# A change to a kernel

A Trainium2 kernel in raw Bass. Each change is traced through the code before it is run; then its result is given, and at the end why.

## The inputs

From the reference program:

~~~python
kernel_name = 'mk_prb_d1_jaxref_r8_335738'
_drawn_inputs = setup_inputs
def setup_inputs(seed: int=0):
    np.random.seed(seed)
    _w = jnp.asarray
    def _L0_attn_setup():
        import jax, jax.numpy as jnp
        import numpy as np
        B, T = (4, 256)
        D_MODEL = 128
        N_HEADS = 8
        HEAD_DIM = 32
        KV_LRANK = 64
        def _orthogonalize_per_head(w):
            chunks = w.reshape(N_HEADS, HEAD_DIM, D_MODEL)
            def ns(m):
                A = m @ m.T
                Bm = 1.5 * jnp.eye(HEAD_DIM, dtype=m.dtype) - 0.5 * A
                return Bm @ m
            return jax.vmap(ns)(chunks).reshape(w.shape)
        key = jax.random.key(seed)
        ks = jax.random.split(key, 6)
        def lin(k, out_dim, in_dim):
            bound = 1.0 / np.sqrt(in_dim)
            return jax.random.uniform(k, (out_dim, in_dim), jnp.float32, -bound, bound)
        Wq = _orthogonalize_per_head(lin(ks[0], N_HEADS * HEAD_DIM, D_MODEL))
        return {'x': jax.random.normal(ks[1], (B, T, D_MODEL), jnp.float32), 'Wq': Wq, 'Wkv_down': lin(ks[2], KV_LRANK, D_MODEL), 'Wk_up': lin(ks[3], N_HEADS * HEAD_DIM, KV_LRANK), 'Wv_up': lin(ks[4], N_HEADS * HEAD_DIM, KV_LRANK), 'Wo': lin(ks[5], D_MODEL, N_HEADS * HEAD_DIM)}
    _L0_attn_in = _L0_attn_setup()
    def _L0_ffn_setup():
        import jax, jax.numpy as jnp
        import numpy as np
        B, T, D, F, E = (4, 256, 128, 512, 8)
        key = jax.random.key(seed)
        k = jax.random.split(key, 7)
        x = jax.random.normal(k[0], (B, T, D), dtype=jnp.float32)
        wr = jax.random.normal(k[1], (D,), dtype=jnp.float32)
        br = jnp.zeros((), dtype=jnp.float32)
        W1 = jax.random.normal(k[2], (E, D, F), dtype=jnp.float32) * 0.02
        b1 = jnp.zeros((E, F), dtype=jnp.float32)
        W2 = jax.random.normal(k[3], (E, F, D), dtype=jnp.float32) * 0.02
        b2 = jnp.zeros((E, D), dtype=jnp.float32)
        return {'x': x, 'wr': wr, 'br': br, 'W1': W1, 'b1': b1, 'W2': W2, 'b2': b2}
    _L0_ffn_in = _L0_ffn_setup()
    _d = {'L0_attn_x': _L0_attn_in['x'], 'L0_attn_Wq': _L0_attn_in['Wq'], 'L0_attn_Wkv_down': _L0_attn_in['Wkv_down'], 'L0_attn_Wk_up': _L0_attn_in['Wk_up'], 'L0_attn_Wv_up': _L0_attn_in['Wv_up'], 'L0_attn_Wo': _L0_attn_in['Wo'], 'L0_ffn_wr': _L0_ffn_in['wr'], 'L0_ffn_br': _L0_ffn_in['br'], 'L0_ffn_W1': _L0_ffn_in['W1'], 'L0_ffn_b1': _L0_ffn_in['b1'], 'L0_ffn_W2': _L0_ffn_in['W2'], 'L0_ffn_b2': _L0_ffn_in['b2']}
    _x0 = _d['L0_attn_x']
    _d['L0_attn_x'] = jax.random.normal(jax.random.fold_in(jax.random.key(seed), 1), (32, 256, 128), dtype=_x0.dtype)
    del _x0
    return _d
def setup_inputs(seed=0):
    import zlib
    import numpy as np
    out = dict(_drawn_inputs(seed))
    spreads = {'L0_ffn_b1': (0.0, 0.8), 'L0_ffn_b2': (0.0, 0.8)}
    factors = {'L0_attn_Wq': 7.008,
     'L0_attn_Wkv_down': 4.32,
     'L0_attn_Wk_up': 6.992,
     'L0_attn_Wv_up': 4.04,
     'L0_attn_Wo': 4.083,
     'L0_ffn_wr': 6.754,
     'L0_ffn_W1': 8.0,
     'L0_ffn_W2': 8.0}
    for name, (base, spread) in spreads.items():
        noise = np.random.default_rng([zlib.crc32(name.encode()), seed]).standard_normal(out[name].shape)
        drawn = base * np.exp(spread * noise) if base else spread * noise
        out[name] = jnp.asarray(drawn.astype(out[name].dtype))
    for name, factor in factors.items():
        out[name] = (out[name] * factor).astype(out[name].dtype)
    return out
~~~

## The kernel

This version passes the check below. Parts that the changes do not touch are left out, as marked.

~~~python
from contextlib import ExitStack
import concourse.bass as bass
from concourse import mybir
P = 128
F32 = mybir.dt.float32
F16 = mybir.dt.float16
I32 = mybir.dt.int32
ALU = mybir.AluOpType
ACT = mybir.ActivationFunctionType
AX = mybir.AxisListType
WS = 16.0
EPS = 1e-5
def attention_moe_block(nc, x, wqT, wkvd, wkupT, wvupT, woT, wr, br, W1, b1T, W2, b2, out):
    B, T, D = x.shape
    HD = 32
    NH = wqT.shape[1] // HD
    R = wkvd.shape[0]
    E, _, F = W1.shape
    NTOK = B * T
    NC = NTOK // P
    SB = 4 * P
    NSB = NTOK // SB
    HG = 4
    NG = NH // HG
    NU = NSB * NG
# ... lines 26 to 32 stand in the diff
    W1E = 2 * F + 8
    WE = W1E + 2 * F
    SCALE = float(HD) ** -0.5
# ... lines 36 to 39 left out
    xsort = nc.dram_tensor("xsort", (NT * P, D), F32).ap()
    ysort = nc.dram_tensor("ysort", (NT * P, D), F32).ap()
    wsplit = nc.dram_tensor("wsplit", (E, P, WE // 2), F32).ap()
    with ExitStack() as ctx:
        def sb(name, shape, dt):
            return ctx.enter_context(nc.sbuf_tensor(name, shape, dt))
        def sem(name):
            return ctx.enter_context(nc.semaphore(name))
        acc = sb("acc", [P, NC, D], F32)
        xn_all = sb("xn_all", [P, NC, D], F32)
        wf32 = xn_all[:, :, :].rearrange("p c d -> p (c d)")
# ... lines 51 to 53 left out
        stk = sb("stk", [P, 4, 2, HG, SB], F16)
# ... lines 55 to 64 left out
        wk_s = sb("wk_s", [D, 2, NH * HD], F16)
        wv_s = sb("wv_s", [D, 2, NH * HD], F16)
        wo_s = sb("wo_s", [P, NG, D], F32)
# ... lines 68 to 74 stand in the diff
        route = sb("route", [P, 184], F32)
        b2s = sb("b2s", [P, D], F16)
        pos = sb("pos", [P, NC], I32)
        texp = sb("texp", [P, 88], I32)
# ... lines 79 to 86 left out
        wq_f, wkup_f, wvup_f = prob_f[:, 1024:1280], prob_f[0:R, 1280:1536], prob_f[0:R, 1536:1792]
        wkvd_f = prob_f[0:R, 1792:1920]
# ... lines 89 to 92 left out
        lnb = padd_f[:, 384:384 + NC * 6].rearrange("p (s c) -> p s c", c=NC)
        ones16 = padd_f[0:16, 768:768 + SB // 2].bitcast(F16)
        keys, kf, kgt, ef = (padd_f[:, 1024 + 64 * i:1088 + 64 * i] for i in range(4))
# ... lines 96 to 101 stand in the diff
        cum = oT_f[:, 1536:2048].rearrange("p (e c) -> p e c", e=E)
        place = rinv[:, :, :].rearrange("p a t -> p (a t)")
        ct_e, iota_t, tsum = route[:, 0:8], route[:, 8:96], route[:, 96:184]
# ... lines 105 to 109 left out
        cmp = xTh[:, 0:1408].bitcast(F32).rearrange("p (t e) -> p t e", e=E)
# ... lines 111 to 115 left out
        hh = split[:, 0, :, :]
        hl = split[:, 1, :, :]
# ... lines 118 to 123 stand in the diff
        sp_small = sem("sp_small")
        sp_x0 = [sem(f"sp_x0_{i}") for i in range(4)]
        sp_x = [sem(f"sp_x{i}") for i in range(4)]
        sp_zero = sem("sp_zero")
# ... lines 128 to 133 stand in the diff
        act_cast = sem("act_cast")
        dve_set = sem("dve_set")
        pe_fold = sem("pe_fold")
# ... lines 137 to 140 left out
        dve_ln = sem("dve_ln")
# ... lines 142 to 151 left out
        dve_rt = sem("dve_rt")
# ... lines 153 to 155 left out
        pe_v = sem("pe_v")
        act_qh = sem("act_qh")
        act_kh = sem("act_kh")
        dve_ql = sem("dve_ql")
# ... lines 160 to 166 stand in the diff
        act_mT = sem("act_mT")
        sp_mrow = sem("sp_mrow")
# ... lines 169 to 178 left out
        pool_scat = [sem(f"pool_scat{i}") for i in range(2)]
        sp_ld = [sem(f"sp_ld{i}") for i in range(2)]
        sp_st = [sem(f"sp_st{i}") for i in range(2)]
        pe_fT = sem("pe_fT")
        dve_fTh = sem("dve_fTh")
        sp_b1 = sem("sp_b1")
        sp_w1 = [sem(f"sp_w1_{i}") for i in range(NB)]
# ... lines 186 to 195 left out
        def experts_of(first, count, engine):
            return nc.values_load_multi_w_load_instructions(
                texp[0:1, first + 2:first + 2 + count], engines=[engine], min_val=0, max_val=E - 1,
                skip_runtime_bounds_check_because="a count of 0 to 8 experts, limited to 7 on the chip")[1]
# ... lines 200 to 203 left out
        def _(sp):
# ... lines 205 to 210 left out
            def load_x(q):
                sp.dma_start(acc_of(q * NC // 4, NC // 4), rows_of(x_rows, q * NC // 4, NC // 4)).then_inc(sp_x[q], 16)
            load_x(1)
            for dst, src in ((wq_f, wqT), (wkvd_f, wkvd), (wkup_f, wkupT), (wvup_f, wvupT),
# ... lines 215 to 217 left out
                sp.dma_start(dst, src).then_inc(sp_small, 16)
            load_x(2)
            load_x(3)
            def load_weights(e):
# ... lines 222 to 234 stand in the diff
            def load_stack(v, k):
                def part(row, side, src):
                    sp.dma_start(stk[row:row + 32, k % 4, side, :, :], split[:, k % 2, src, :]
                                 ).then_inc(sp_stk[k % 4], 16)
                sp.wait_ge(act_qh, v + 1)
                part(64, 1, 1)
                part(0, 1, 1)
                sp.wait_ge(dve_ql, v + 1)
                part(32, 1, 3)
                sp.wait_ge(act_kh, v + 1)
                part(64, 0, 2)
                part(32, 0, 2)
                sp.wait_ge(dve_kl, v + 1)
                part(0, 0, 0)
            def store_out(s, chunk, row):
# ... lines 250 to 260 stand in the diff
                    s = u - NU // 2 - 2
# ... lines 262 to 283 stand in the diff
                             ).then_inc(sp_ld[g % 2], 16)
            def store_group(g):
                sp.wait_ge(dve_y, 4 * g + 4)
                sp.dma_start(ysort[4 * P * g:4 * P * (g + 1), :].rearrange("(c p) d -> p c d", p=P),
                             ys[:, 4 * (g % 2):4 * (g % 2) + 4, :]).then_inc(sp_st[g % 2], 16)
            def load_w1(t, e):
# ... lines 290 to 339 stand in the diff
            with sp.Fori(NIT // 2 + 1, NIT - 1) as it:
                body(it, 1, False, False)
# ... lines 342 to 344 left out
            sp.wait_ge(sp_out, 16 * NSB)
        @block.gpsimd
        def _(pool):
            c = [0]
            def step(ins):
                c[0] += 1
                ins.then_inc(pool_const, 1)
                pool.wait_ge(pool_const, c[0])
            step(nc.gpsimd.memset(ident[:], 0.0))
            step(nc.gpsimd.affine_select(out=ident[:], in_=ident[:], compare_op=ALU.not_equal, fill=1.0,
                                         base=0, pattern=[[-1, P]], channel_multiplier=1))
            step(nc.gpsimd.tensor_copy(ident16[:], ident[:]))
# ... lines 357 to 363 stand in the diff
            step(nc.gpsimd.iota(iota_ei, pattern=[[1, E]], base=0, channel_multiplier=0))
            step(nc.gpsimd.iota(iota_ti, pattern=[[1, 88]], base=-2, channel_multiplier=0))
            step(nc.gpsimd.tensor_copy(iota_e, iota_ei))
            step(nc.gpsimd.tensor_copy(iota_t, iota_ti))
            def norm(s):
                pool.wait_ge(dve_ln, s // 4 + 1)
                for ch in (4 * s + 2, 4 * s + 3):
                    ins = nc.gpsimd.tensor_scalar(xn_all[:, ch, :], acc[:, ch, :], lnb[:, 3, ch:ch + 1],
                                                  lnb[:, 4, ch:ch + 1], ALU.mult, ALU.add)
                ins.then_inc(pool_xn, 1)
            def weights_low(e):
                pool.wait_ge(act_w, e + 1)
                nc.gpsimd.tensor_tensor(
                    wblk[e % 3][:, :, 1, :], wstage[e % 4].rearrange("p (b n) -> p b n", b=8),
                    wblk[e % 3][:, :, 0, :], ALU.subtract).then_inc(pool_lo, 1)
            def router_weights():
                pool.wait_ge(sp_small, 16 * 10)
# ... lines 381 to 400 left out
            def hidden_low(t, k):
                pool.wait_ge(dve_hh, t + 1)
                nc.gpsimd.tensor_tensor(hl[:, k, :], h32[:, k % 2, :], hh[:, k, :], ALU.subtract).then_inc(pool_hl, 1)
            def hidden_lows():
# ... lines 405 to 413 stand in the diff
                    in_=xn_all[:, j, :], in_offset=None).then_inc(pool_scat[g % 2], 16)
            def gather(s, i):
# ... lines 416 to 418 left out
                nc.gpsimd.indirect_dma_start(
                    out=yg[:, s % 2, i, :], out_offset=None, in_=ysort,
                    in_offset=bass.IndirectOffsetOnAxis(ap=pos[:, j:j + 1], axis=0)
                ).then_inc(pool_g[s % 2], 16)
# ... lines 423 to 429 stand in the diff
                        pool.wait_ge(sp_st[par], 16 * NT // 8)
                done = 0
# ... lines 432 to 448 left out
        def _(act):
            n = [0]
            def cast(dst, src, scale):
                n[0] += 1
                nc.scalar.activation(dst, src, ACT.Copy, scale=scale).then_inc(act_cast, 1)
            def norm(s):
                for ch in (4 * s, 4 * s + 1):
                    ins = nc.scalar.activation(xn_all[:, ch, :], acc[:, ch, :], ACT.Identity,
                                               scale=lnb[:, 3, ch:ch + 1], bias=lnb[:, 4, ch:ch + 1])
                ins.then_inc(act_xn, 1)
            def evac(s):
                act.wait_ge(pe_xT, s + 1)
                nc.scalar.activation(xTh[:, s * SB:(s + 1) * SB], bank[2 + s % 3], ACT.Copy).then_inc(act_xTh, 1)
            def expert_weights(e):
                act.wait_ge(sp_w[e % 4], 32 * (e // 4 + 1))
                if e >= 3:
                    act.wait_ge(sp_ws[e % 3], 32 * (e // 3))
                nc.scalar.activation(wblk[e % 3][:, :, 0, :], wstage[e % 4].rearrange("p (b n) -> p b n", b=8),
                                     ACT.Copy, scale=WS)
                nc.scalar.activation(wstage[e % 4], wstage[e % 4], ACT.Copy, scale=WS).then_inc(act_w, 1)
            def q_high(v, k, b=6):
# ... lines 470 to 473 left out
                nc.scalar.activation(split[:, k % 2, 1, :], bank[b], ACT.Copy,
                                     scale=1.0 / WS).then_inc(act_qh, 1)
            def k_high(v, k, b=7):
# ... lines 477 to 480 left out
                nc.scalar.activation(split[:, k % 2, 2, :], bank[b], ACT.Copy,
                                     scale=1.0 / WS).then_inc(act_kh, 1)
            def root(q):
                cols = slice(q * NC // 4, (q + 1) * NC // 4)
                act.wait_ge(dve_var, q + 1)
                nc.scalar.activation(lnb[:, 2, cols], lnb[:, 1, cols], ACT.Sqrt).then_inc(act_sd, 1)
            def v_copy(v, k):
                act.wait_ge(pe_v, v + 1)
                if not isinstance(v, int) or v >= 4:
                    act.wait_ge(pe_pv, v * 2 - 4 - 2 * (k % 2))
                nc.scalar.activation(vt[:, (k // 2) % 2, 2 * (k % 2):2 * (k % 2) + 2, :].rearrange("p a c -> p (a c)"),
                                     bank[6], ACT.Copy, scale=1.0 / WS).then_inc(act_v, 1)
            def exp(u, n, first):
# ... lines 494 to 497 left out
                nc.scalar.activation(prob[:, bb, h, :, :].rearrange("p a c -> p (a c)"), bank[2 + n % 2],
                                     ACT.Exp, scale=SCALE).then_inc(act_exp, 1)
            def recip(b, par):
# ... lines 501 to 503 left out
                nc.scalar.activation(lnl[:], bank[4 + par][:, T:2 * T], ACT.Ln).then_inc(act_ln, 1)
# ... lines 505 to 507 left out
                nc.scalar.activation(rinv[:, par, :], lnl[:], ACT.Exp, scale=-1.0).then_inc(act_rinv, 1)
            def max_T(w, b=4):
                act.wait_ge(pe_mT, w + 1)
                if not isinstance(w, int) or w > 0:
# ... lines 512 to 521 stand in the diff
                    if qk:
                        q_high(u + 3, k + 3)
# ... lines 524 to 530 left out
                    if nxt:
                        max_T(u + 1)
# ... lines 533 to 543 stand in the diff
                    act.wait_ge(pool_hl, t - 1)
                b1 = w1_f[:, t % NB, F:F + FC]
# ... lines 546 to 549 left out
                ins.then_inc(act_h32, 1)
            root(0)
# ... lines 552 to 564 stand in the diff
                    cast(b1c[:], b1c[:], WS)
                    cast(b2s[0:E, :], b2_f[0:E, :], WS)
                    cast(b2s[32:32 + E, :], b2_f[32:32 + E, :], WS)
# ... lines 568 to 597 stand in the diff
            for t in range(NT):
                hidden_out(t)
# ... lines 600 to 603 left out
            for bb in range(2):
                recip(2 * NU - 2 + bb, bb)
# ... lines 606 to 611 stand in the diff
            V.memset(b2s[:], 0.0).then_inc(dve_set, 1)
            c = [0]
            def step(ins):
                c[0] += 1
                ins.then_inc(dve_keys, 1)
                dve.wait_ge(dve_keys, c[0])
            def statistics(s):
                if s < 4:
                    dve.wait_ge(sp_x0[s], 16)
                else:
                    dve.wait_ge(sp_x[s // 4], 16)
                for ch in range(4 * s, 4 * s + 4):
                    V.bn_stats(stats[:, ch:ch + 1, :], acc[:, ch:ch + 1, :]).then_inc(dve_stat, 1)
            def variance(q):
                ch = slice(q * NC // 4, (q + 1) * NC // 4)
                dve.wait_ge(dve_stat, (q + 1) * NC // 4)
                me, m2e, mo, m2o = (stats[:, ch, i] for i in (1, 2, 4, 5))
                V.tensor_tensor(lnb[:, 5, ch], me, mo, ALU.add).then_inc(dve_stat2, 1)
                V.tensor_tensor(lnb[:, 2, ch], m2e, m2o, ALU.add).then_inc(dve_stat2, 1)
                step(V.tensor_tensor(lnb[:, 0, ch], me, mo, ALU.subtract))
                step(V.tensor_tensor(lnb[:, 1, ch], lnb[:, 0, ch], lnb[:, 0, ch], ALU.mult))
                step(V.tensor_scalar(lnb[:, 1, ch], lnb[:, 1, ch], 0.25, EPS, ALU.mult, ALU.add))
                dve.wait_ge(dve_stat2, 2 * q + 2)
                V.tensor_scalar(lnb[:, 0, ch], lnb[:, 5, ch], 0.5, None, ALU.mult)
                V.scalar_tensor_tensor(lnb[:, 1, ch], lnb[:, 2, ch], 1.0 / D, lnb[:, 1, ch],
                                       ALU.mult, ALU.add).then_inc(dve_var, 1)
            def scale_bias(q):
                ch = slice(q * NC // 4, (q + 1) * NC // 4)
                dve.wait_ge(act_sd, q + 1)
                step(V.reciprocal(lnb[:, 3, ch], lnb[:, 2, ch]))
                dve.wait_ge(dve_var, q + 1)
                V.scalar_tensor_tensor(lnb[:, 4, ch], lnb[:, 0, ch], -1.0, lnb[:, 3, ch],
                                       ALU.mult, ALU.mult).then_inc(dve_ln, 1)
                dve.wait_ge(dve_ln, q + 1)
            def low_T(s):
                dve.wait_ge(act_xTh, s + 1)
                cols = slice(s * SB, (s + 1) * SB)
                V.tensor_tensor(xTl[:, cols], bank[2 + s % 3], xTh[:, cols], ALU.subtract).then_inc(dve_xTl, 1)
# ... lines 650 to 654 left out
            def q_low(v, k, b=6):
                low_part(v, k, dve_ql, act_qh, 1, 3, b)
            def k_low(v, k, b=7):
                low_part(v, k, dve_kl, act_kh, 2, 0, b)
            def low(dst, src, high, scale):
                V.scalar_tensor_tensor(dst, src, scale, high, ALU.mult, ALU.subtract).then_inc(dve_ws, 1)
# ... lines 661 to 667 left out
            def expert_ids(part):
                if part == 0:
                    dve.wait_ge(pool_const, 13)
                    dve.wait_ge(pe_key, NSB)
# ... lines 672 to 676 left out
                else:
# ... lines 678 to 681 left out
                    V.tensor_tensor(oh, ef.unsqueeze(1).broadcast_to([P, E, NC]),
                                    iota_e.unsqueeze(2).broadcast_to([P, E, NC]), ALU.is_equal).then_inc(dve_rt, 1)
            def ranks(part):
                if part == 0:
                    dve.wait_ge(pe_rank, 1)
                    V.tensor_tensor_scan(cum.rearrange("p e c -> p (e c)"), place,
                                         bank[5], 0.0, ALU.mult, ALU.add).then_inc(dve_rank, 1)
# ... lines 689 to 692 left out
                if part == 2:
                    dve.wait_ge(pe_rank, 2)
                    V.tensor_tensor(cum, bank[5].rearrange("p (e c) -> p e c", e=E), cum, ALU.add).then_inc(dve_rank, 1)
# ... lines 696 to 707 left out
                if part == 6:
                    step(V.tensor_tensor(cum, cum, oh, ALU.mult))
# ... lines 710 to 722 stand in the diff
                col = 4 * h + 2 * bb
                if n == 0 and (not isinstance(w, int) or w >= 2):
                    dve.wait_ge(pe_mT, w - 1)
                V.tensor_reduce(negm[:, k % 2, col:col + 2], bank[n % 2].rearrange("p (a c) -> p a c", a=2),
                                AX.X, ALU.max, negate=True).then_inc(dve_max, 1)
            def normalise(b, par, k, s):
# ... lines 729 to 731 left out
                V.tensor_tensor(oT[:, (k // 2) % 2, k % 2, par * T:(par + 1) * T], bank[4 + par][:, 0:T],
                                rinv[:, par, :], ALU.mult).then_inc(dve_on, 1)
# ... lines 734 to 747 left out
            def expert_sum(s, par):
                dve.wait_ge(dve_acc, s + 1)
                dve.wait_ge(pool_g[par], (s - par) * 32 + 64)
# ... lines 751 to 757 stand in the diff
                    qk = not (last and k >= 1)
                    for n in range(8):
# ... lines 760 to 762 left out
                        if f and half == 0:
                            if n < 2:
                                expert_ids(n)
                            if n >= 4 and n < 7:
# ... lines 767 to 774 stand in the diff
                            key_add(u, n - 1)
# ... lines 776 to 789 left out
            def tok_high(t):
                dve.wait_ge(pe_fT, t + 1)
# ... lines 792 to 812 left out
            for s in range(4):
                statistics(s)
            variance(0)
# ... lines 816 to 860 stand in the diff
                tok_low(t)
            finish_unit(NU // 2 - 1)
            dve.wait_ge(sp_stk[1], 96 * (NIT // 2 + 1))
            dve.wait_ge(sp_stk[2], 96 * (NIT // 2 + 1))
# ... lines 865 to 880 left out
            residual(NSB - 1)
            expert_sum(NSB - 1, 1)
# ... lines 883 to 891 stand in the diff
                mm(dst, lh, rl, start=False, stop=False)
                return mm(dst, ll, rh, start=False, stop=True)
# ... lines 894 to 901 left out
            def token_T(s):
                pe.wait_ge(act_xn, s + 1)
                pe.wait_ge(pool_xn, s + 1)
                if s >= 3:
                    pe.wait_ge(dve_xTl, s - 2)
                for i in range(4):
                    ins = nc.tensor.transpose(bank[2 + s % 3][:, i * P:(i + 1) * P], xn_all[:, s * 4 + i, :], ident[:])
                ins.then_inc(pe_xT, 1)
            def token_keys(s):
                pe.wait_ge(dve_xTl, s + 1)
                for c in range(4 * s, 4 * s + 4):
                    toks = slice(c * P, (c + 1) * P)
                    mm(bank[5][:, 6 * c:6 * c + 3], xTh[:, toks], wr_s[:, 0:3], start=True, stop=True)
                    ins = mm(bank[5][:, 6 * c + 3:6 * c + 6], xTl[:, toks], wr_s[:, 0:3], start=True, stop=True)
                ins.then_inc(pe_key, 1)
            def proj_v(v, sbv, k, qdone):
# ... lines 918 to 922 left out
                ins.then_inc(pe_v, 1)
            def scores(w, n, k, wslot_round):
                bb, h = n // 4, n % 4
                s = k % 4
                if n == 0:
                    pe.wait_ge(sp_stk[s], wslot_round * 96 + 96)
                if not (isinstance(w, int) and 8 * w + n < 2):
                    pe.wait_ge(dve_max, 8 * w + n - 1)
                for qc in range(2):
                    t0 = bb * T
                    ins = mm(bank[n % 2][:, qc * T:(qc + 1) * T],
                             stk[0:96, s, 1, h, t0 + qc * P:t0 + (qc + 1) * P],
                             stk[0:96, s, 0, h, t0:t0 + T], start=True, stop=True)
                ins.then_inc(pe_s, 1)
            def scores_T(u, n, k):
# ... lines 938 to 942 left out
                for kc in range(2):
                    t0 = bb * T
# ... lines 945 to 985 left out
            def body(it, half, first, last):
                for k in range(UPI):
# ... lines 988 to 993 left out
                    for n in range(8):
# ... lines 995 to 1015 left out
                        if n == 1 and qk:
                            if f:
                                pe.wait_ge(dve_kl, u + 3)
                            elif half == 1 or not first:
                                pe.wait_ge(dve_acc, it * 2 + k // 2 - 1)
# ... lines 1021 to 1030 left out
            def tok_T(t):
                if t % 4 == 0:
                    pe.wait_ge(sp_ld[t // 4 % 2], t // 8 * 16 + 16)
                nc.tensor.transpose(bank[t % 2][:, 0:P], xs[:, t % 8, :], ident[:]).then_inc(pe_fT, 1)
            def hidden(t):
                pe.wait_ge(sp_w1[t % NB], t // NB * 16 + 16)
# ... lines 1037 to 1045 left out
            def output(t, e):
# ... lines 1047 to 1058 left out
                mm(dst[:, 0:D], sel[:, bass.ds(e, 1), :].squeeze(1), b2s[:], start=False, stop=False)
                ins = mm(dst[:, 0:2 * D], hh[:, k, f], hi_lo, start=False, stop=True)
# ... lines 1061 to 1103 stand in the diff
            pe.wait_ge(dve_rt, 3)
            pe.wait_ge(dve_max, 8 * (NU // 2 - 1) + LEAD + 8)
            tok_T(0)
# ... lines 1107 to 1113 stand in the diff
                ex += experts_of(t, 1, mybir.EngineType.PE)
                if t + 2 < NT:
# ... lines 1116 to 1121 stand in the diff
            output(NT - 1, ex[NT - 1])
            pe.wait_ge(dve_y, NT)
# ... lines 1124 to 1163 left out
~~~

## The check

Each version is built for the chip and then run in the instruction-level simulator with its race detector on. The run must end, and the outputs must be finite and agree with the reference within bounds. A version can fail by a data race, a semaphore race, a deadlock, NaN or inf, wrong values, a read of memory that it has not written, or a refusal by the build. The simulator fills memory that was never written with NaN and refuses most reads of bytes that still belong to an earlier tile.

## Change 1, to the kernel above

~~~diff
--- before.py
+++ after.py
@@ -26,7 +26,8 @@
     UPI = 4
     NIT = NU // UPI
     LEAD = 13
-    WSTEP = (4, 5, 7, 8, 10, 11, 13, 14)
+    WSTEP = (6, 8, 10, 12)
+    EARLY = len(WSTEP)
     FC = F // P
     NT = NC + E
     NB = 7
@@ -68,7 +69,6 @@
         ident = sb("ident", [P, P], F32)
         ident16 = sb("ident16", [P, P], F16)
         ones = sb("ones", [P, P], F32)
-        zrow = sb("zrow", [P, D], F32)
         wr_s = sb("wr_s", [D, 4], F16)
         sel = sb("sel", [P, E, P], F16)
         b1c = sb("b1c", [P, E * FC], F32)
@@ -96,6 +96,7 @@
         ki = padd_f[:, 1280:1344].bitcast(I32)
         iota_ti = padd_f[:, 1472:1560].bitcast(I32)
         oT_f = oT[:, :, :, :].rearrange("p a b c -> p (a b c)")
+        zero = oT_f[:, 0:1024]
         oh = oT_f[:, 1024:1280].bitcast(F16).rearrange("p (e c) -> p e c", e=E)
         earlier = oT_f[:, 1280:1344].bitcast(F16)
         onesh = oT_f[:, 1344:1408].bitcast(F16)
@@ -118,6 +119,9 @@
         w2 = wf[:, 0:E * 2 * F]
         w1 = wf[:, E * 2 * F:E * 2 * F + NB * W1E].rearrange("p (a n) -> p a n", a=NB)
         w1_f = wf32[:, E * F:E * F + NB * W1E // 2].rearrange("p (a n) -> p a n", a=NB)
+        lraw = [wf32[:, 4096 + 1024 * i:5120 + 1024 * i] for i in range(2)]
+        lout = [wf32[:, 6144 + 1024 * i:7168 + 1024 * i] for i in range(2)]
+        lblk = [w.bitcast(F16).rearrange("p (b s n) -> p b s n", b=8, s=2) for w in lout]
         yg = wf[:, 0:2048].bitcast(F32).rearrange("p (a c n) -> p a c n", a=2, c=4)
         psum = ctx.enter_context(nc.psum_tensor("psum", [P, 8, 512], F32))
         bank = [psum[:, i, :] for i in range(8)]
@@ -128,6 +132,10 @@
         sp_w = [sem(f"sp_w{i}") for i in range(4)]
         sp_ws = [sem(f"sp_ws{i}") for i in range(3)]
         sp_wf = sem("sp_wf")
+        sp_lw = [sem(f"sp_lw{i}") for i in range(2)]
+        sp_ls = [sem(f"sp_ls{i}") for i in range(2)]
+        act_lw = sem("act_lw")
+        dve_lw = sem("dve_lw")
         pool_const = sem("pool_const")
         pool_lo = sem("pool_lo")
         act_w = sem("act_w")
@@ -160,7 +168,7 @@
         dve_kl = sem("dve_kl")
         act_v = sem("act_v")
         sp_stk = [sem(f"sp_stk{i}") for i in range(4)]
-        sp_ones = [sem(f"sp_ones{i}") for i in range(2)]
+        sp_ones = sem("sp_ones")
         pe_s = sem("pe_s")
         dve_max = sem("dve_max")
         pe_mT = sem("pe_mT")
@@ -222,13 +230,26 @@
                 sp.dma_start(wstage[e % 4][:, 0:F], W1[e]).then_inc(sp_w[e % 4], 16)
                 sp.dma_start(wstage[e % 4][:, F:2 * F].rearrange("p (c d) -> p c d", c=FC),
                              W2[e].rearrange("(c p) d -> p c d", p=P)).then_inc(sp_w[e % 4], 16)
+            zrows = xsort.rearrange("(p n) d -> p (n d)", p=P)
+            def load_late(e):
+                i = e % 2
+                if e >= EARLY + 2:
+                    sp.wait_ge(dve_lw, e - EARLY - 1)
+                sp.dma_start(lraw[i][:, 0:F], W1[e]).then_inc(sp_lw[i], 16)
+                sp.dma_start(lraw[i][:, F:2 * F].rearrange("p (c d) -> p c d", c=FC),
+                             W2[e].rearrange("(c p) d -> p c d", p=P)).then_inc(sp_lw[i], 16)
+            def store_late(e):
+                i = e % 2
+                sp.wait_ge(dve_lw, e - EARLY + 1)
+                sp.dma_start(wsplit[e, :, 0:F], lout[i][:, 0:F]).then_inc(sp_ls[i], 16)
+                sp.dma_start(wsplit[e, :, W1E // 2:], lout[i][:, F:2 * F]).then_inc(sp_ls[i], 16)
             def store_weights(e):
                 sp.wait_ge(pool_lo, e + 1)
                 sp.dma_start(wsplit[e, :, 0:F], wout_f[e % 3][:, 0:F]).then_inc(sp_ws[e % 3], 16)
                 sp.dma_start(wsplit[e, :, W1E // 2:], wout_f[e % 3][:, F:2 * F]).then_inc(sp_ws[e % 3], 16)
-            def store_zeros(i):
-                rows = xsort[9 * P * i:9 * P * (i + 1), :].rearrange("(c p) d -> p c d", p=P)
-                sp.dma_start(rows, zrow[:].unsqueeze(1).broadcast_to([P, 9, D])).then_inc(sp_zero, 16)
+            def store_zeros(first, count):
+                for i in range(first, first + count):
+                    sp.dma_start(zrows[:, i * 1024:(i + 1) * 1024], zero).then_inc(sp_zero, 16)
             def load_max(w, k):
                 sp.wait_ge(act_mT, w + 1)
                 sp.dma_start(stk[96:97, k % 4, 1, :, :], mT[0:16, :]).then_inc(sp_mrow, 16)
@@ -250,11 +271,34 @@
                 sp.wait_ge(dve_out, s + 1)
                 sp.dma_start(out_rows[bass.ds(row, SB), :].rearrange("(b p i) d -> p b i d", p=P, i=2),
                              acc[:, bass.ds(chunk, 4), :].rearrange("p (b i) d -> p b i d", i=2)).then_inc(sp_out, 16)
-            def load_w2(e, par, rounds):
-                column = e * F if isinstance(e, int) else sp.snap(e * F)
-                sp.wait_ge(pool_scat[par], 128 * rounds)
-                sp.dma_start(wf32[:, bass.ds(column, F)], wsplit[bass.ds(e, 1), :, W1E // 2:].squeeze(0)
-                             ).then_inc(sp_wf, 16)
+            def load_w2(e):
+                g = 4 + e // 2
+                sp.wait_ge(pool_scat[g % 2], 128 * (g // 2 + 1))
+                if e >= EARLY:
+                    sp.wait_ge(sp_ls[e % 2], 32 * ((e - EARLY) // 2 + 1))
+                sp.dma_start(wf32[:, e * F:(e + 1) * F], wsplit[e, :, W1E // 2:]).then_inc(sp_wf, 16)
+            def early_weights(u):
+                if u == 9:
+                    for par in range(2):
+                        sp.wait_ge(pool_scat[par], 128 * 2)
+                    load_late(EARLY)
+                    load_late(EARLY + 1)
+                if u == 11:
+                    store_late(EARLY)
+                    store_late(EARLY + 1)
+                    load_late(EARLY + 2)
+                    load_late(EARLY + 3)
+                    load_w2(0)
+                    load_w2(1)
+                if u == 12:
+                    load_w2(2)
+                    load_w2(3)
+                if u == 13:
+                    store_late(EARLY + 2)
+                    store_late(EARLY + 3)
+                if u == 14:
+                    load_w2(4)
+                    load_w2(5)
             def body(it, half, first, last):
                 for k in range(UPI):
                     u = unit_of(it, k)
@@ -262,22 +306,16 @@
                     stores = half == 1 and not (first and k < 2)
                     if stores:
                         chunk, row = (s * 4, s * SB) if isinstance(s, int) else (sp.snap(s * 4), sp.snap(s * SB))
-                    zeros = half == 0 and first and k < 2
-                    if zeros:
-                        store_zeros(4 * k)
-                        store_zeros(4 * k + 1)
+                    if half == 0 and u == NU // 2 - 1:
+                        first_tiles()
                     if not (last and k >= 1):
                         load_stack(u + 3, k + 3)
-                    if zeros:
-                        store_zeros(4 * k + 2)
                     if not (last and k == 3):
                         load_max(u + 1, k + 1)
-                    if zeros:
-                        store_zeros(4 * k + 3)
                     if stores:
                         store_out(s, chunk, row)
-                    if half == 0 and k % 2 == 1 and not first:
-                        load_w2(it * 2 - 2 + k // 2, k // 2, it)
+                    if half == 0:
+                        early_weights(u)
             def load_group(g):
                 sp.dma_start(xs[:, 4 * (g % 2):4 * (g % 2) + 4, :],
                              xsort[4 * P * g:4 * P * (g + 1), :].rearrange("(c p) d -> p c d", p=P)
@@ -290,50 +328,57 @@
                 if t >= NB:
                     sp.wait_ge(act_h32, t - NB + 1)
                 sp.dma_start(w1_f[:, t % NB, :], wsplit[bass.ds(e, 1), :, 0:W1E // 2].squeeze(0)).then_inc(sp_w1[t % NB], 16)
-            def experts():
+            def first_tiles():
+                sp.wait_ge(dve_rt, 3)
+                ex.extend(experts_of(0, 8, mybir.EngineType.SP))
+                for i in range(2):
+                    sp.wait_ge(sp_ls[i], 64)
+                for t in range(NB):
+                    load_w1(t, ex[t])
                 for par in range(2):
-                    sp.wait_ge(pool_scat[par], 128 * NIT // 2)
-                sp.wait_ge(pe_v, NU // 2)
+                    sp.wait_ge(pool_scat[par], 128 * 4)
                 load_group(0)
                 load_group(1)
-                load_w2(E - 2, 0, NIT // 2)
-                load_w2(E - 1, 1, NIT // 2)
-                sp.wait_ge(dve_rt, 3)
-                for t0 in range(0, NT, 8):
-                    ex = experts_of(t0, 8, mybir.EngineType.SP)
-                    for t in range(t0, t0 + 8):
-                        load_w1(t, ex[t - t0])
-                        if t % 4 == 0 and t >= 12:
-                            store_group(t // 4 - 3)
-                        if t % 4 == 2 and 6 <= t < NT - 2:
-                            sp.wait_ge(pe_fT, t - 2)
-                            load_group((t + 2) // 4)
+                load_w2(E - 2)
+                load_w2(E - 1)
+            def experts():
+                for t in range(NB, NT):
+                    if t % 8 == 0:
+                        ex.extend(experts_of(t, 8, mybir.EngineType.SP))
+                    load_w1(t, ex[t])
+                    if t % 4 == 0 and t >= 12:
+                        store_group(t // 4 - 3)
+                    if t % 4 == 2 and 6 <= t < NT - 2:
+                        sp.wait_ge(pe_fT, t - 2)
+                        load_group((t + 2) // 4)
                 for g in range(NT // 4 - 3, NT // 4):
                     store_group(g)
+            ex = []
             for e in range(4):
                 load_weights(e)
             load_stack(0, 0)
+            sp.wait_ge(dve_set, 1)
+            store_zeros(0, 2)
             load_stack(1, 1)
             sp.wait_ge(act_cast, 2)
             sp.dma_start(wsplit[:, :, F:W1E // 2].rearrange("e p c -> p e c"),
                          b1c[:].rearrange("p (e c) -> p e c", e=E)).then_inc(sp_b1, 16)
-            for e in range(E):
-                if e == 6:
-                    sp.wait_ge(pool_const, 9)
-                    for j in range(2):
-                        sp.dma_start(stk[96:97, j, 0, :, :], ones16[4 * j:4 * j + 4, :]).then_inc(sp_ones[0], 16)
-                    load_max(0, 0)
+            store_zeros(2, 2)
+            for e in range(EARLY):
                 store_weights(e)
-                if e < 4:
-                    load_weights(e + 4)
+                if e < 3:
+                    store_zeros(4 + e, 1)
             for i in range(3):
-                sp.wait_ge(sp_ws[i], 32 * len(range(i, E, 3)))
+                sp.wait_ge(sp_ws[i], 32 * len(range(i, EARLY, 3)))
+            sp.wait_ge(pool_const, 8)
+            for j in range(4):
+                sp.dma_start(stk[96:97, j, 0, :, :], ones16[4 * j:4 * j + 4, :]).then_inc(sp_ones, 16)
+            load_stack(2, 2)
+            load_max(0, 0)
+            store_zeros(7, 2)
             sp.wait_ge(sp_b1, 16)
-            for j in range(2, 4):
-                sp.dma_start(stk[96:97, j, 0, :, :], ones16[4 * j:4 * j + 4, :]).then_inc(sp_ones[1], 16)
-            load_stack(2, 2)
             body(0, 0, True, False)
-            with sp.Fori(1, NIT // 2) as it:
+            for it in range(1, NIT // 2):
                 body(it, 0, False, False)
             experts()
             body(NIT // 2, 1, True, False)
@@ -357,7 +402,6 @@
             step(nc.gpsimd.memset(ones[:], 1.0))
             step(nc.gpsimd.memset(ones16, 1.0))
             step(nc.gpsimd.memset(onesh, 1.0))
-            step(nc.gpsimd.memset(zrow[:], 0.0))
             step(nc.gpsimd.memset(earlier, 0.0))
             step(nc.gpsimd.affine_select(out=earlier, in_=earlier, compare_op=ALU.is_gt, fill=-1.0,
                                          base=0, pattern=[[1, P]], channel_multiplier=-1))
@@ -405,9 +449,9 @@
                 with pool.Fori(0, NT // 4) as it:
                     for k in range(4):
                         hidden_low(it * 4 + k, k)
-            def scatter(j):
-                g = j // 8
-                if j % 8 == 0 and g >= 2:
+            def scatter(i):
+                g, j = i // 8, (i + NC // 2) % NC
+                if i % 8 == 0 and g >= 2:
                     pool.wait_ge(pool_scat[g % 2], 128 * (g // 2))
                 nc.gpsimd.indirect_dma_start(
                     out=xsort, out_offset=bass.IndirectOffsetOnAxis(ap=pos[:, j:j + 1], axis=0),
@@ -423,7 +467,7 @@
             for u in range(NU):
                 if u == 2:
                     pool.wait_ge(dve_rt, 2)
-                    pool.wait_ge(sp_zero, 16 * 8)
+                    pool.wait_ge(sp_zero, 16 * 9)
                 if u == NU // 2:
                     hidden_lows()
                     for par in range(2):
@@ -512,10 +556,18 @@
                     act.wait_ge(sp_mrow, 16 * w)
                 nc.scalar.activation(mT[0:16, :], bank[b][:, 0:64].bitcast(F16)[0:16, :],
                                      ACT.Copy).then_inc(act_mT, 1)
+            def late_weights(e):
+                i = e % 2
+                act.wait_ge(sp_lw[i], 32 * ((e - EARLY) // 2 + 1))
+                if e >= EARLY + 2:
+                    act.wait_ge(sp_ls[i], 32)
+                nc.scalar.activation(lblk[i][:, :, 0, :], lraw[i].rearrange("p (b n) -> p b n", b=8),
+                                     ACT.Copy, scale=WS).then_inc(act_lw, 1)
             def body(it, first, last):
                 for k in range(UPI):
                     u = unit_of(it, k)
                     f = first and k == 0
+                    late = {10: EARLY, 12: EARLY + 2}.get(u) if isinstance(u, int) else None
                     qk = not (last and k >= 1)
                     nxt = not (last and k == 3)
                     exp(u, 0, f)
@@ -533,11 +585,15 @@
                     exp(u, 4, f)
                     if not f:
                         recip(u * 2 - 1, 1)
+                    if late is not None:
+                        late_weights(late)
                     exp(u, 5, f)
                     exp(u, 6, f)
                     if nxt:
                         v_copy(u + 1, k + 1)
                     exp(u, 7, f)
+                    if late is not None:
+                        late_weights(late + 1)
             def hidden_out(t):
                 act.wait_ge(pe_h, t + 1)
                 if t >= 2:
@@ -552,13 +608,14 @@
             act.wait_ge(dve_ln, 1)
             norm(0)
             norm(1)
+            norm(2)
+            root(1)
             for s in range(NSB):
-                if s + 2 < NSB:
-                    act.wait_ge(dve_ln, (s + 2) // 4 + 1)
-                    norm(s + 2)
                 evac(s)
-                if s == 0:
-                    root(1)
+                if s + 3 < NSB:
+                    act.wait_ge(dve_ln, (s + 3) // 4 + 1)
+                    norm(s + 3)
+                if s == 1:
                     act.wait_ge(sp_small, 16 * 10)
                     act.wait_ge(dve_set, 1)
                     cast(wq_s[:, 0, :], wq_f, WS)
@@ -568,30 +625,29 @@
                     act.wait_ge(pe_fold, 1)
                     cast(wk_s[:, 0, :], bank[6][:, 0:256], WS)
                     cast(wv_s[:, 0, :], bank[6][:, 256:512], WS)
-                if s == 2:
+                if s == 3:
                     k_high(0, 0)
                     q_high(0, 0)
-                if s == 3:
+                    root(2)
+                if s == 4:
                     k_high(1, 1)
                     q_high(1, 1)
-                if s == 4:
+                if s == 5:
                     v_copy(0, 0)
-                    root(2)
-                if s == 5:
+                if s == 6:
                     k_high(2, 2)
-                if s == 6:
+                    root(3)
+                if s == 7:
                     q_high(2, 2)
-                if s == 8:
-                    root(3)
-                if s == 14:
+                if s == 15:
                     max_T(0, 7)
                 if s in WSTEP:
                     expert_weights(WSTEP.index(s))
             nc.scalar.preload_act_table_set("natural_log_exp_and_others")
-            act.wait_ge(pool_lo, E)
-            act.wait_ge(sp_ws[2], 32 * len(range(2, E, 3)))
+            act.wait_ge(pool_lo, EARLY)
+            act.wait_ge(sp_ws[2], 32 * len(range(2, EARLY, 3)))
             body(0, True, False)
-            with act.Fori(1, NIT // 2) as it:
+            for it in range(1, NIT // 2):
                 body(it, False, False)
             for bb in range(2):
                 recip(NU - 2 + bb, bb)
@@ -606,6 +662,7 @@
         @block.vector
         def _(dve):
             V = nc.vector
+            V.memset(zero, 0.0)
             V.memset(upto[:, 0:1], 0.0)
             V.memset(negm[:], 0.0)
             V.memset(place, 1.0)
@@ -710,13 +767,15 @@
                 if part == 7:
                     step(V.reduce_sum(posf, cum.rearrange("p e c -> p c e"), AX.X))
                     V.tensor_copy(pos[:], posf).then_inc(dve_rt, 1)
-            def tile_experts():
-                dve.wait_ge(pe_v, 6)
-                step(V.tensor_tensor(cmp, ct_e.unsqueeze(1).broadcast_to([P, 88, E]),
-                                     iota_t.unsqueeze(2).broadcast_to([P, 88, E]), ALU.is_le))
-                step(V.reduce_sum(tsum, cmp, AX.X))
-                step(V.tensor_scalar(tsum, tsum, float(E - 1), None, ALU.min))
-                V.tensor_copy(texp[:], tsum).then_inc(dve_rt, 1)
+            def tile_experts(part):
+                if part == 0:
+                    dve.wait_ge(pe_v, 6)
+                    step(V.tensor_tensor(cmp, ct_e.unsqueeze(1).broadcast_to([P, 88, E]),
+                                         iota_t.unsqueeze(2).broadcast_to([P, 88, E]), ALU.is_le))
+                else:
+                    step(V.reduce_sum(tsum, cmp, AX.X))
+                    step(V.tensor_scalar(tsum, tsum, float(E - 1), None, ALU.min))
+                    V.tensor_copy(texp[:], tsum).then_inc(dve_rt, 1)
             def row_max(w, n, k):
                 dve.wait_ge(pe_s, 8 * w + n + 1)
                 bb, h = n // 4, n % 4
@@ -751,7 +810,12 @@
                 a4 = acc[:, bass.ds(s * 4, 4), :]
                 V.scalar_tensor_tensor(a4, yg[:, par, :, :], 1.0 / (WS * WS), a4, ALU.mult, ALU.add
                                        ).then_inc(dve_out, 1)
-            def body(it, half, first, last, experts=False):
+            def late_low(e):
+                i = e % 2
+                dve.wait_ge(act_lw, e - EARLY + 1)
+                V.scalar_tensor_tensor(lblk[i][:, :, 1, :], lraw[i].rearrange("p (b n) -> p b n", b=8), WS,
+                                       lblk[i][:, :, 0, :], ALU.mult, ALU.subtract).then_inc(dve_lw, 1)
+            def body(it, half, first, last):
                 for k in range(UPI):
                     u = unit_of(it, k)
                     f = first and k == 0
@@ -767,8 +831,15 @@
                                 ranks(n - 4)
                         if first and half == 0 and k == 1 and 1 <= n < 6:
                             ranks(n + 2)
-                        if experts and k == 3 and n == 0:
-                            tile_experts()
+                        if half == 0 and isinstance(u, int):
+                            if u in (10, 12) and n == 7:
+                                late_low(EARLY + u - 10)
+                            if u in (11, 13) and n == 2:
+                                late_low(EARLY + u - 10)
+                            if u == 13 and n in (4, 6):
+                                tile_experts(n // 2 - 2)
+                            if u == 1 and n == 2:
+                                dve.wait_ge(sp_zero, 16 * 9)
                         if n == 0 and not f and not (last and k == 3):
                             key_add(u - 1, 7, 2 - half)
                         if last and k >= 2 and n > 0:
@@ -816,45 +887,44 @@
             scale_bias(0)
             for s in range(4, 8):
                 statistics(s)
+            variance(1)
+            scale_bias(1)
             for s in range(NSB):
                 low_T(s)
                 if s == 0:
-                    variance(1)
+                    statistics(8)
+                    statistics(9)
                 if s == 1:
-                    scale_bias(1)
                     weight_lows()
-                    statistics(8)
+                    statistics(10)
                 if s == 2:
-                    statistics(9)
-                    statistics(10)
+                    statistics(11)
+                    variance(2)
+                if s == 3:
                     k_low(0, 0)
                     q_low(0, 0)
-                if s == 3:
-                    statistics(11)
+                    scale_bias(2)
+                    statistics(12)
+                if s == 4:
                     k_low(1, 1)
                     q_low(1, 1)
-                    variance(2)
-                if 5 <= s < 13:
-                    row_max(0, s - 5, 0)
+                    statistics(13)
                 if s == 5:
-                    scale_bias(2)
-                    statistics(12)
-                    k_low(2, 2)
-                if s == 6:
-                    statistics(13)
-                    q_low(2, 2)
-                if s == 7:
                     statistics(14)
                     statistics(15)
                     variance(3)
-                if s == 9:
+                if 6 <= s < 14:
+                    row_max(0, s - 6, 0)
+                if s == 6:
+                    k_low(2, 2)
+                if s == 7:
+                    q_low(2, 2)
                     scale_bias(3)
             for n in range(LEAD - 8):
                 row_max(1, n, 1)
             body(0, 0, True, False)
-            with dve.Fori(1, NIT // 2 - 1) as it:
+            for it in range(1, NIT // 2):
                 body(it, 0, False, False)
-            body(NIT // 2 - 1, 0, False, False, experts=True)
             key_add(NU // 2 - 1, 7, 2)
             for t in range(2):
                 tok_high(t)
@@ -883,9 +953,6 @@
         @block.tensor
         def _(pe):
             mm = nc.tensor.matmul
-            pe.wait_ge(sp_small, 16 * 10)
-            mm(bank[6][:, 0:256], wkvd_f, wkup_f, start=True, stop=True)
-            mm(bank[6][:, 256:512], wkvd_f, wvup_f, start=True, stop=True).then_inc(pe_fold, 1)
             pe.wait_ge(pool_const, 4)
             def split_mm(dst, lh, ll, rh, rl):
                 mm(dst, lh, rh, start=True, stop=False)
@@ -1061,43 +1128,46 @@
                 ins.then_inc(pe_y, 1)
             token_T(0)
             token_T(1)
-            for s in range(2, NSB):
+            token_T(2)
+            pe.wait_ge(sp_small, 16 * 10)
+            mm(bank[6][:, 0:256], wkvd_f, wkup_f, start=True, stop=True)
+            mm(bank[6][:, 256:512], wkvd_f, wvup_f, start=True, stop=True).then_inc(pe_fold, 1)
+            for s in range(3, NSB):
                 token_T(s)
-                if s == 2:
+                if s == 3:
                     pe.wait_ge(dve_ws, 4)
                     pe.wait_ge(dve_xTl, 1)
                     proj_k(0, 0, 0)
                     proj_q(0, 0, 0)
-                    pe.wait_ge(pool_const, 20)
-                if s == 3:
+                    pe.wait_ge(pool_const, 19)
+                if s == 4:
                     pe.wait_ge(dve_kl, 1)
                     proj_k(1, 0, 1)
                     pe.wait_ge(dve_ql, 1)
                     proj_q(1, 0, 1)
-                if s == 4:
+                if s == 5:
                     proj_v(0, 0, 0, 2)
-                if s == 5:
+                if s == 6:
                     pe.wait_ge(dve_kl, 2)
                     proj_k(2, 1, 2)
-                if s == 6:
+                if s == 7:
                     pe.wait_ge(act_v, 1)
                     proj_q(2, 1, 2)
-                if s == 13:
+                if s == 14:
                     pe.wait_ge(dve_kl, 3)
                     transpose_max(0, 0, 7)
-                token_keys(s - 2)
-                if 4 <= s < 12:
-                    scores(0, s - 4, 0, 0)
-            token_keys(NSB - 2)
-            token_keys(NSB - 1)
+                token_keys(s - 3)
+                if 5 <= s < 13:
+                    scores(0, s - 5, 0, 0)
+            for s in range(NSB - 3, NSB):
+                token_keys(s)
             for n in range(2):
                 scores(1, n, 1, 0)
-            pe.wait_ge(sp_ones[0], 32)
+            pe.wait_ge(sp_ones, 64)
             for n in range(2):
                 scores_T(0, n, 0)
             for n in range(2, LEAD - 8):
                 scores(1, n, 1, 0)
-            pe.wait_ge(sp_ones[1], 32)
             body(0, 0, True, False)
             with pe.Fori(1, NIT // 2) as it:
                 body(it, 0, False, False)
@@ -1107,7 +1177,6 @@
             tok_T(1)
             values(NU - 1, 3, 1, NU // 2)
             sums(NU // 2 - 1, 1, False, 0)
-            pe.wait_ge(sp_wf, 16 * E)
             hidden(0)
             ex = []
             for t in range(NT):
@@ -1116,6 +1185,8 @@
                     tok_T(t + 2)
                 if t + 1 < NT:
                     hidden(t + 1)
+                if t == 2:
+                    pe.wait_ge(sp_wf, 16 * E)
                 if t >= 2:
                     output(t - 2, ex[t - 2])
             output(NT - 2, ex[NT - 2])
~~~

### Trace

1. Hunks in order.
 - Constants: `WSTEP = (6, 8, 10, 12)`, `EARLY` = 4.
 - `zrow` is gone; `zero = oT_f[:, 0:1024]`.
 - New views `lraw`, `lout`, `lblk` lie in `wf32`.
 - New semaphores `sp_lw`, `sp_ls`, `act_lw`, `dve_lw`; `sp_ones` becomes one semaphore.
 - SP: `load_late`, `store_late`, nine zero stores, a new `load_w2`, `early_weights`, `first_tiles`, a new prologue, an unrolled first half.
 - Pool: one constant step fewer, scatter order rotated by `NC // 2`, zero wait 16*9.
 - ACT: `late_weights`, norms one tile further ahead, prologue one step later, unrolled half.
 - DVE: memset of `zero`, split `tile_experts`, `late_low`, reordered statistics, a zero wait at u=1.
 - PE: fold after `token_T(2)`, lag 3 in the prologue, one ones wait, `sp_wf` wait moved to t == 2.

2. Sizes: B=32, T=256 give NC=64, NSB=16, NU=32, NIT=8, NT=72, F=512, W1E=1032. `wf32` is 8192 columns per partition, and chunk j occupies 128j to 128j+127.

3. Zeros. `xsort` has 9216 rows, so `zrows` is [128, 9216], and nine 1024-column stores cover it exactly. The calls are (0,2), (2,2), 4, 5, 6, (7,2), nine in all. Pool and DVE wait for 144, the total, so no partial count can pass.

4. Who writes `zero` first? `V.memset(zero, 0.0)` precedes the `b2s` memset that carries `dve_set`. The Trainium skill (PSUM page) calls the VectorE queue strict FIFO, and the increment belongs to a later instruction of that queue. SP waits `dve_set` 1 before the first store. Does `oT` overwrite it too soon? `normalise` writes `oT[:, 0, k % 2]`, the same 1024 columns. ACT's `if not f: recip(u*2-1, 1)` at exp 4 and the trailing `recip(NU-2+bb, bb)` place unit 0's reciprocals in unit 1. DVE waits 144 at u=1, n=2. The exact n of the even `normalise` is left out. `oh`, `earlier`, `onesh` and `cum` start at 1024 or later.

5. Pool constants. Old steps: ident 1, 2; ident16 3; ones 4; ones16 5; onesh 6; zrow 7; earlier 8, 9; iotas and copies 10 to 13. Now earlier ends at 8, iotas at 12, the router weights at 19. SP's 8 and PE's 19 match. `pe.wait_ge(pool_const, 4)` precedes the removed step. DVE's unchanged 13 now asks for one router step more than the iota copies; PE already needs 19, so it is reached and merely stricter.

6. Prologue cycle check. Before its loop ACT runs root(0), norms 0 to 2 and root(1). root(1) needs `dve_var` 2, from `variance(1)`, now before DVE's loop, behind scale_bias(0) and statistics 4 to 7. norm(4) at s=1 needs `dve_ln` 2, from scale_bias(1), which needs root(1). Fold: PE waits `sp_small` after token_T(2), which needs norm(2), already issued; ACT's fold wait is at s=1. token_T(3) needs `dve_xTl` 1.

7. Middle: DVE s=2 gives variance(2); ACT s=3 roots it after k_high(0), q_high(0), which PE produces at s=3; DVE s=3 does the lows, then scale_bias(2). norm(8) at ACT s=5 uses that. variance(3) at DVE s=5, root(3) at ACT s=6, scale_bias(3) at DVE s=7, norm(12) at ACT s=9. Scores n runs at PE s=n+5, row_max n at DVE s=n+6; scores n needs `dve_max` n-1, produced at DVE s=n+4. transpose_max at PE s=14 follows row_max 7 at s=13, and max_T comes at ACT s=15. No cycle.

8. Early weights: e=0..3 have four stages and three output blocks. expert_weights(3) at s=12 waits `sp_ws[0]` 32, from store_weights(0). SP reaches that store after stack 1 and the b1 cast, both early. Final SP waits are 64, 32, 32; ACT's is 32 for slot 2. The ones DMAs for all stack slots now follow those waits, and PE waits `sp_ones` 64 = 4*16. Pool's call sites of `weights_low` are left out.

9. Scatter aliasing. i=0..31 uses chunks 32 to 63, groups 0 to 3; i=32..63 uses chunks 0 to 31. SP at u=9 waits 256 on both parities, so all of columns 4096 to 8191 have been read. `lraw` is 4096 to 6143 and `lout` 6144 to 8191. `load_w2(e)` writes columns 512e, chunks 4e to 4e+3, in group 4+e//2. e=0 waits parity 0 at 384, groups 0, 2, 4; e=7 waits parity 1 at 512. Each matches.

10. Late pipeline. e=4: SP loads at u=9, ACT high part at u=10 after exp 4 (`sp_lw[0]` 32), DVE low part at u=10 n=7. e=5: ACT after exp 7 of unit 10, DVE u=11 n=2. SP u=11 stores both, then loads e=6 after `dve_lw` 1 and e=7 after 2, so `lraw` is free; DVE's wait implies ACT's read finished. ACT u=12 waits `sp_lw` 64 and `sp_ls` 32, protecting `lout`. DVE finishes at u=13 n=2, and SP stores at u=13. ACT's exp(10, 7) does not need DVE's unit 11, since row maxima lead by 13 tiles.

11. Could the `sp_ls` 32 wait for `load_w2(4)` at u=14 be met by second-round stores? Those stores were issued only after `dve_lw` 3, which follows ACT's own `sp_ls[0]` 32 wait. The first 32 therefore belong to round one.

12. `first_tiles` at u=15: `dve_rt` 3 comes from DVE u=13 n=6. `w1_f` covers 4096 to 7707, over `lraw` and `lout`; both `sp_ls` waits are 64, so the stores have read everything. `ex` is defined before the body call. PE's `sp_wf` 128 wait precedes output(0), the first reader of w2; hidden uses `sp_w1`.

13. Removed wait: `sp.wait_ge(pe_v, NU // 2)` before `load_group(0)`. The placement of `xs` is left out. By then SP has passed load_stack(17) and load_max(15), whose ACT work in unit 14 follows v_copy(14). Only the value projection of unit 15, which reads columns 3840 to 4095, is left unordered by that chain. If `xs` lies lower, the chain covers it.

14. Can `first_tiles` hang before load_stack(18) and load_max(16)? It waits all 64 scatters. Unit 15's exponentials need maxima 15 and stacks 16 and 17, all issued. The scatter schedule on Pool is left out; hidden_lows at u=16 follows the scatters of the earlier units.

15. `tile_experts` at u=13 needs `pe_v` 6, covering columns 0 to 1535 of `xTh`, wider than `cmp`'s 1408. Each part chains through `step`.

16. Forecast: printed counts and aliases agree. The riskiest new access is the late reuse of `xn_all` columns 4096 to 8191, closed by the two `pool_scat` waits of 256 and the rotated order. Remaining doubt lies in the removed `pe_v` wait and Pool's unseen pacing. The version should pass.

Verdict before the run: it passes the check (chance of passing: 70 in 100).

### Result

The version deadlocked.

~~~text
DeadlockException: Deadlock detected!
simulate(): machine quiescent with 8 timeline(s) still parked — deadlock:
  Core 0: PE waits for SP, SP waits for ACT, ACT waits for PE.
  The program has branches, so an instruction said to be still to come may never run.
  Core 0: PE is stuck at I-7881 (Matmult, kernel.py:1101): sp_ld0 (Sem177) is 16 and must be >= 32. SP I-507 (DMACopy, kernel.py:320) would add 16, but comes 2 instructions after I-13589, where SP is stuck; 6 more instructions would add to it.
  Core 0: SP is stuck at I-13589 (FusedRegOps, just before kernel.py:330): act_h32 (Sem193) is 7 and must be >= 8. ACT I-2913 (Activation, kernel.py:604) would add 1, but comes 4 instructions after I-2909, where ACT is stuck; 64 more instructions would add to it.
  Core 0: ACT is stuck at I-2909 (EventSemaphore, just before kernel.py:604): pe_h (Sem192) is 7 and must be >= 8. PE I-7895 (Matmult, kernel.py:1111) would add 1, but comes 13 instructions after I-7881, where PE is stuck; 64 more instructions would add to it.
  Core 0: PL is stuck at I-1708 (TensorTensor, kernel.py:447): dve_hh (Sem194) is 6 and must be >= 7. DVE I-4785 (TensorCopy, kernel.py:874) would add 1, but comes 3 instructions after I-4781, where DVE is stuck; 65 more instructions would add to it.
  Core 0: DVE is stuck at I-4781 (EventSemaphore, just before kernel.py:865): pe_fT (Sem181) is 8 and must be >= 9. PE I-7881 (Matmult, kernel.py:1101) would add 1, but PE is stuck at it; 63 more instructions would add to it.
~~~

## Trying a fix

PE is stuck in `tok_T(8)`: `sp_ld0` is 16 and must be 32, the count of `load_group(0)` plus `load_group(2)`. Nothing issues group 2. `first_tiles` loads groups 0 and 1; the old loop loaded group 2 at t == 6, but `for t in range(NB, NT)` starts at 7, so its first `load_group` is group 3, at t == 10. The next addition is group 4 at t == 14, behind `load_w1(14)`, where SP wants `act_h32` 8. ACT lacks `pe_h` 8 from PE, so the ring closes. A repair has to issue group 2 once `pe_fT` is 4. It belongs at the head of `experts()`: inside `first_tiles`, that wait would hold up `load_stack(18)` and `load_max(16)`. The tail's `experts_of` and `store_group` calls lose nothing.

~~~diff
--- before.py
+++ after.py
@@ -343,4 +343,6 @@
                 load_w2(E - 1)
             def experts():
+                sp.wait_ge(pe_fT, 4)
+                load_group(2)
                 for t in range(NB, NT):
                     if t % 8 == 0:
~~~

Loads become 0, 1, 2 and 3 to 17, all eighteen groups, so `tok_T(8)` finds 32. PE reaches `pe_fT` 4 after `hidden(1)`, whose weights are among the seven tiles already issued, so the new wait should not hang. It also keeps group 2 off `xs` slots 0 to 3 until they are read. The doubt left is a hidden fault later on, above all the dropped `pe_v` wait and the unseen placement of `xs`. Chance of passing: 85 in 100.

The patched version passed the check.

The pass confirms that the missing group was the fault and that no other failure was hidden behind it in this check, the dropped `pe_v` wait included; the patched version was not run on a chip. The patch cures the fault: it supplies the lost load. The wait for `pe_fT` 4 stands where the old pass 6 had it, before `load_w1(7)`, so no order beyond the earlier kernel's is added and nothing of the change is given up.

## Why change 1 failed

The rule comes from the code: a wait for a total needs enough increments that can be issued without passing that wait. Before the change one loop from 0 to NT issued weight loads and group loads together, so its pass 6 supplied the third group. Of these two, the peeling carried over the weight loads alone.

A chip would hang too: the Trainium skill (debugging hangs) names an unsatisfiable set of semaphore waits as a cause. Not run there.

The trace in hindsight. No step visited the loop in `experts()`. Step 1 listed `first_tiles` but not the new start `for t in range(NB, NT)`. Step 12 checked `first_tiles` and step 13 the removed `pe_v` wait, yet neither asked what else the old passes 0 to 6 did. Step 16's "printed counts and aliases agree" thus covered a count that no step shows being made: the `load_group` calls set against the totals that `tok_T` waits for. That claim and the forecast of a pass were false.

Step 14 asked only whether `first_tiles` could hang; the run got past it. Step 13's doubt about the `pe_v` wait was not what stopped the run, and the patched version passes without that wait.

To carry over. When the first iterations of a loop are peeled into another function, list every action those iterations performed, conditional ones included, and match each moved or surviving semaphore increment to the consumer's wait totals.
